# A change to a kernel

A Trainium2 kernel in raw Bass. Each change is traced through the code before it is run; then its result is given, and at the end why.

## The inputs

From the reference program:

~~~python
kernel_name = 'mk_macaron_d1_jaxref_r8_0ca6c4'
~~~

The reference program's inputs, by name, type and shape:

~~~text
L0_attn_x: float32 [8, 512, 128]
L0_attn_Wq: float32 [128, 128]
L0_attn_bq: float32 [128]
L0_attn_Wk: float32 [128, 128]
L0_attn_bk: float32 [128]
L0_attn_Wv: float32 [128, 128]
L0_attn_bv: float32 [128]
L0_attn_gamma: float32 [128]
L0_attn_beta: float32 [128]
L0_ffn_ln_gamma: float32 [128]
L0_ffn_ln_beta: float32 [128]
L0_ffn_router_w: float32 [8, 128]
L0_ffn_gate_up_w: float32 [8, 768, 128]
L0_ffn_down_w: float32 [8, 128, 384]
L0_ffn_shared_gate_up_w: float32 [256, 128]
L0_ffn_shared_down_w: float32 [128, 128]
~~~

## The kernel

This version passes the check below. Parts that the changes do not touch are left out, as marked.

~~~python
import itertools
from collections import namedtuple
from contextlib import ExitStack
import concourse.bass as bass
from concourse import mybir
F32 = mybir.dt.float32
BF16 = mybir.dt.bfloat16
I32 = mybir.dt.int32
ALU = mybir.AluOpType
ACT = mybir.ActivationFunctionType
AX_X = mybir.AxisListType.X
P = 128
D = 128
NT = 32
TB = 4
STEPS = 8
GROUPS = ((3, 3, 2), (7, 1))
LISTS = ((2, 3, 6, 8), (3, 5, 6, 7, 8))
NG = sum(len(g) for g in GROUPS)
FIRST_CHAINS = (0, 1, 2, 3, 5, 8)
LATE = (3,)
EMPTY_AT = ()
RING, XRING = STEPS, 4
NE = 8
FF = 384
FC = FF // P
XW = D + 1
RESULTS = 2 * NT * P
YB = 12
EPS = 1e-5
SCALE = 128 ** -0.5
SLOPE = 0.01
TAKEN = -3.0e38
TAKEN_BELOW = -2.9e38
RSQRT_SEED = float(0x5F3759DF)
KTOP = 32
NSTEP = 3
def sums(counts):
    return tuple(itertools.accumulate(counts, initial=0))
SPARE = NE - 1
Phase = namedtuple("Phase", "layer group steps at lo hi blocks first last")
def phases():
    group = 0
    for layer in range(2):
        for lo, end in itertools.pairwise(sums(GROUPS[layer])):
            listed, at = 0, lo
            for to in (n for n in LISTS[layer] if lo < n <= end):
# ... lines 48 to 52 left out
PHASE = tuple(phases())
PHASES = len(PHASE)
FLUSHES = sums(p.last for p in PHASE)
FIRST = sums(p.blocks for p in PHASE)
STEPS_OF = tuple(p.steps for p in PHASE if p.last)
REGION = tuple(TB * n * P + P for n in STEPS_OF)
ROWS = tuple(NE * r + SPARE * P for r in REGION)
ROW0 = sums(ROWS)
GROUP_ROWS = -(-ROW0[-1] // NG)
MOST_B = max(p.blocks for p in PHASE)
Turn = namedtuple("Turn", "a A J p mixed searched routed")
def turns():
    searched = [[None] * EMPTY_AT.count(s) + [s] for s in range(STEPS)]
    a = [None, None, *itertools.chain(*searched), None, None]
    of = [(a[n], a[n - 1], a[n - 2], None if n + 1 == len(a) or a[n + 1] in LATE else a[n + 1]) for n in range(2, len(a))]
    for n, t in enumerate(of):
        yield Turn(*t, *(sum(u[k] is not None for u in of[:n + 1]) for k in (1, 0, 2)))
TURNS = tuple(turns())
ALONE = (0,) + LATE
LAST_G = STEPS_OF[-1]
RUNS = (0, FIRST[len(LISTS[0])], FIRST[-1])
WEAVE = {
    "sp": """
        8 3 2 14 2 2 8 5 35 z1 8 50 z1 7 26 z2 58 5 10 2 4 60 4 2 z1 6 z1 2 z1 3 z6""",
    "pe": """
        z4 1 2 1 1 z1 1 2 z4 1 3 3 z1 2 4 2 9 z1 1 4 2 4 z1 1 4 3 4 z1 2 4 2 4 z1 2 106 3 z1 3 z1 17 3 z1 3 3 3 4 12 3 z1 3 6 1 7 12 4 3 8 z1 21 3 z1 3 z1 3 4
        7 z2 1 z1 3 4 z1 4 z1 3 4 11 1 z1 1 z1 1 1 z5 3 1 3 z1 1 3 4 z1 3 z1 3 4 12 1 z1 1 z1 3 4 z1 4 z1 3 2 8 z2 2 z2 2 19 4 3 6 z1 23 4 3 2 z2""",
    "act": """
        z11 1 2 1 z4 2 2 z6 1 z4 1 5 3 3 z4 6 3 z4 1 4 3 z4 1 6 3 1 11 4 66 z3 3 2 z1 3 9 z3 3 3 z5 1 2 3 9 z3 3 3 z5 3 z4 1 5 10 z3 3 3 2 z4 1 z3 17 z3 3 3
        z1 2 z1 2 5 z8 3 z1 1 z1 2 z8 6 z1 3 8 z8 2 1 1 z1 1 z8 1 z2 1 z7 2 z1 2 z1 1 2 z8 5 z1 3 9 z8 3 z1 1 z1 2 z8 6 z1 3 7 z14 2 1 10 z3 4 3 3 z4 15 2 1
        z1 3 3 3 7 5 6""",
    "dve": """
        z51 1 z3 1 z1 1 z6 1 z14 1 z7 1 z2 1 z1 1 z68 2 z9 1 z7 1 z13 1 z9 1 z4 1 z1 1 z10 1 z14 1 z13 2 z4 1 z1 1 z10 1 z10 1 z4 1 z1 1 z5 1 z2 18 z3 1 z5 1
        z4 1 z7 1 z11 1 1 z1 1 z3 1 z2 1 z3 1 z9 1 z8 1 z11 1 z4 1 z4 1 z3 1 z3 1 z3 1 z7 1 z13 1 1 1 z4 1 z4 1 z7 1 z6 1 z3 1 z9 1 z17 1 z12 1 z3 1 1 z5 1
        z12 1 z3 1 z3 1 z1 1 z6 1 z5 1 z8 1 z13 1 z28 1 z3 1 z4 1 z5 1 z7 1 z7 1 1 z89 2 z9 1 z32 1 z3 1 z4 1 z4 1 z8 1 z3 1 z4 1 z13 1 z40 1 1 1 z5 1 z6 1
        z46 1 z17 1 z2 1 z4 1 z10 1 z2 1 1 z23 1 z1 1 z19 1 1 z2 1 z14 4 z25 1 z16 2 z5 2 z2 30 z7 2 z7 2 z7 3 z7 2 z7 1 z7 1 z8""",
    "pool": """
        z20 1 1 z2 1 z1 1 z2 2 2 z2 4 z1 2 z1 2 z1 3 2 z1 1 z1 2 z1 2 1 1 2 z1 2 2 2 2 z1 4 4 4 4 4 3 5 z1 2 4 4 4 2 2 z1 28 18 6 z1 4 z1 4 z1 2 2 z1 6 8 z1 2
        2 z2 2 1 z2 1 z8 6 4 z1 2 2 2 z2 2 2 z1 6 z1 2 2 1 z5 1 z2 1 5 z1 2 4 2 z1 8 z1 2 2 4 2 z1 1 5 z3 2 6 3 5 z1 4 4""",
}
VALUES, AFTER, AFTER_LATE, PICKS, SHARED, SHARED_LATE = 9, 13, 12, 19, 26, 31
def block_parts(ahead=True):
    for e in range(NE):
        yield e, 4
    for lo, hi in itertools.pairwise(RUNS):
        down = lo
        if ahead:
            yield lo, 0
        for B in range(lo, hi):
            if not ahead:
                yield B, 0
            elif B + 1 < hi:
                yield B + 1, 0
            yield B, 1
            if B > lo and B in FIRST:
                yield B - 1, 3
                down = B
            yield B, 2
            upto = B if B + 1 in FIRST else B - 1
            while down < upto:
                yield down, 3
                down += 1
        yield hi - 1, 3
class Weave:
    def __init__(self, name, kinds, make, ahead=True):
        counts = [[0] * int(w[1:]) if w[0] == "z" else [int(w)] for w in WEAVE[name].split()]
        self.counts = itertools.chain(*counts)
        self.parts = (p for p in block_parts(ahead) if p[1] in kinds)
        self.make = make
    def __call__(self):
        for _ in range(next(self.counts)):
            self.make(*next(self.parts))
    def rest(self):
        assert next(self.counts, None) is None
        for p in self.parts:
            self.make(*p)
def macaron(nc, x, wq, bq, wk, bk, wv, bv, ga, ba, gf, bf, rw, guw, dnw, sguw, sdnw, out, xs, yt):
    ctx = ExitStack()
    with ctx:
        def sb(name, shape, dt=F32):
            return ctx.enter_context(nc.sbuf_tensor(name, shape, dt))
        def sem(name):
            return ctx.enter_context(nc.semaphore(name))
        def bank(name):
            return ctx.enter_context(nc.psum_tensor(name, [P, TB, P], F32))
        ps_g = bank("ps_g0"), bank("ps_g1")
        ps_u, ps_h = bank("ps_u"), bank("ps_h")
        ps_x, ps_y = bank("ps_x"), bank("ps_y")
        w0, w1 = bank("w0"), bank("w1")
        weight_banks = ps_g[0], ps_u, ps_h, ps_x, ps_y, ps_g[1]
        ps_lg = w1[:, 0, 0:TB * NE].rearrange("p (t e) -> p t e", e=NE)
        ps_pf = w1[:, 1, 0:(TB + 1) * NE].rearrange("p (t e) -> p t e", e=NE)
        def ff(t):
            return t[:, 0:FC, :].rearrange("p c f -> p (c f)")
        ident = sb("ident", [P, P])
        upper = sb("upper", [P, P], BF16)
        ones = sb("ones", [P, P], BF16)
        one_f = sb("one_f", [P, P])
        first_w = sb("first_w", [P, NE])
        region0 = sb("region0", [P, NG, NE])
        blk_no = sb("blk_no", [P, MOST_B])
        blk_row = sb("blk_row", [P, MOST_B])
        result_no = sb("result_no", [P, NT, 2], I32)
        pads = sb("pads", [P, NE + SPARE, XW])
        ga_b, ba_b, bv_b = (sb(n, [P, D]) for n in ("ga_b", "ba_b", "bv_b"))
        bq_c, bk_c, gf_c, bf_c = (sb(n, [P, 1]) for n in ("bq_c", "bk_c", "gf_c", "bf_c"))
        raw_gu = sb("raw_gu", [P, NE, 2 * FC, D])
        raw_dn = sb("raw_dn", [P, NE, FF])
        raw_sm = sb("raw_sm", [P, 6, P])
        raw_rw = sb("raw_rw", [NE, D])
        gu_t = sb("gu_t", [P, NE, 2 * FF])
        dn_t = sb("dn_t", [P, NE, FF])
        sm_t = sb("sm_t", [P, 6, P])
        rw_t = sb("rw_t", [P, NE])
        sg_t, su_t, sd_t, wq_t, wk_t, wv_t = (sm_t[:, n, :] for n in range(6))
        xres = sb("xres", [P, NT, D])
        lg_all = sb("lg_all", [P, NT, NE])
        oh_all = sb("oh_all", [P, 2, NT, NE])
        m1_all = sb("m1_all", [P, NT])
        gates = sb("gates", [P, 2, NT])
        run = sb("run", [P, NE])
        bn6 = sb("bn6", [P, NT, 6])
        mv = sb("mv", [P, NT, 2])
        var_e = sb("var_e", [P, NT])
        rstd = sb("rstd", [P, NT])
        nw_t = sb("nw_t", [P, NT])
        nmr = sb("nmr", [P, NT])
        zz = [sb(f"zz{n}", [P, TB, 2, XW]) for n in range(RING)]
        nz_t = sb("nz_t", [P, TB, P])
        sel = sb("sel", [P, 2 * TB + 1, NE], BF16)
        pos = sb("pos", [P, TB, NE])
        r8 = sb("r8", [P, TB, NE])
        r8b = sb("r8b", [P, TB, NE])
        r16 = sb("r16", [P, 2, TB, NE])
        f4 = sb("f4", [P, TB])
        s_idx = [sb(f"s_idx{n}", [P, 2, TB], I32) for n in range(RING)]
        sg = sb("sg", [P, TB * P])
        sh = sb("sh", [P, TB, P])
        yg = [sb(f"yg{n}", [P, TB, 2, D]) for n in range(2)]
        raw_gu_row = raw_gu[:].rearrange("p e c d -> p (e c d)")
        ends_of_yg = sums([TB * 2 * D] * LAST_G)
        yg_last = [raw_gu_row[:, lo:lo + TB * 2 * D].rearrange("p (t c d) -> p t c d", c=2, d=D) for lo in ends_of_yg[:-1]]
        blocks_at = sums([ends_of_yg[-1], 4 * FF, YB * D])[1:]
        h_t = raw_gu_row[:, blocks_at[0]:blocks_at[1]].rearrange("p (k f) -> p k f", k=4)
        yb = raw_gu_row[:, blocks_at[1]:blocks_at[2]].rearrange("p (k d) -> p k d", k=YB)
        xn = [sb(f"xn{n}", [P, TB, D]) for n in range(XRING)]
        xn_t = sb("xn_t", [P, TB, P])
        q_t = sb("q_t", [P, TB, P])
        k_t = sb("k_t", [P, TB, P])
        v = sb("v", [P, TB, D])
        sc = sb("sc", [P, TB, P])
        top = sb("top", [P, TB, KTOP])
        wk_s = sb("wk_s", [P, TB, P])
        nmax = sb("nmax", [P, TB])
        ex = sb("ex", [P, TB, P])
        pr = sb("pr", [P, TB, P])
        psum_p = sb("psum_p", [P, TB])
        rinv = sb("rinv", [P, TB])
        pr_t = sb("pr_t", [P, TB, P])
        o = sb("o", [P, TB, D])
        rr = sb("rr", [P, TB, D])
        rn = sb("rn", [P, TB, D])
        gt = sb("gt", [P, NT, NE])
        g4 = sb("g4", [P, 6, NT])
        cnt = sb("cnt", [P, NE], I32)
        full = sb("full", [P, NE], I32)
        nbk = sb("nbk", [P, NE])
        more = sb("more", [P, NE])
        skip = sb("skip", [P, NE])
        skip_of = sb("skip_of", [P, NE])
        lead = sb("lead", [P, 1])
        listed = sb("listed", [P, NE + 1])
        bend = sb("bend", [P, NE])
        upto = sb("upto", [P, NE + 1])
        cmpb = sb("cmpb", [P, MOST_B, NE])
        cmpb2 = sb("cmpb2", [P, MOST_B, NE])
        be = sb("be", [P, MOST_B])
        bs = sb("bs", [P, MOST_B])
        tab_w = sb("tab_w", [P, FIRST[-1]], I32)
        tab_r = sb("tab_r", [P, FIRST[-1]], I32)
        ends = sb("ends", [P, NG * NE], I32)
        xin = sb("xin", [P, 4, XW])
        idx = sb("idx", [P, YB], I32)
        ws = raw_dn[:].rearrange("p (k e) f -> p k (e f)", k=4)
        x_t = sb("x_t", [P, 2, P])
        sil = sb("sil", [P, 3, FF])
        ld_f, ld_c, ld_sm, ld_qkv, ld_dn = (sem(n) for n in ("ld_f", "ld_c", "ld_sm", "ld_qkv", "ld_dn"))
        ld_gu = [sem(f"ld_gu{n}") for n in range(2)]
        ld_x = [sem(f"ld_x{n}") for n in range(len(FIRST_CHAINS) - 1)]
        cst, pc, pad_z = sem("cst"), sem("pc"), sem("pad_z")
        wt_ps, wt_a, wt_v, wq_ps, wq_v = (sem(n) for n in ("wt_ps", "wt_a", "wt_v", "wq_ps", "wq_v"))
        bn1, ag1, bn2, ag2, bn3, ag3, nw, nw2, nd = (sem(n) for n in ("bn1", "ag1", "bn2", "ag2", "bn3", "ag3", "nw", "nw2", "nd"))
        z_done, ids = sem("z_done"), sem("ids")
        nzT_ps, nzT_sb, lg_ps, lg_sb = (sem(n) for n in ("nzT_ps", "nzT_sb", "lg_ps", "lg_sb"))
        shG, shU, sg_done, shh, shD, xr_done = (sem(n) for n in ("shG", "shU", "sg_done", "shh", "shD", "xr_done"))
        rc, sel_done, pf_ps = (sem(n) for n in ("rc", "sel_done", "pf_ps"))
        scat = [sem(f"scat{n}") for n in range(RING)]
        tl, tl_e, bl, ended, tab, gts, run0, padded = (
            sem(n) for n in ("tl", "tl_e", "bl", "ended", "tab", "gts", "run0", "padded"))
        cb = sem("cb")
        yld = [sem(f"yld{n}") for n in range(2)]
        yld_last = [[sem(f"yld_last{n}_{h}") for h in range(2)] for n in range(LAST_G)]
        xn_done, xnT_ps, xnT_sb, q_ps, q_sb, k_ps, k_sb, v_ps, v_sb = (
            sem(n) for n in ("xn_done", "xnT_ps", "xnT_sb", "q_ps", "q_sb", "k_ps", "k_sb", "v_ps", "v_sb"))
        s_ps, sc_sb, tk, nm_done, ex_done, pr_done, ri_done, prT_ps, prT_sb, o_ps = (
            sem(n) for n in ("s_ps", "sc_sb", "tk", "nm_done", "ex_done", "pr_done", "ri_done", "prT_ps", "prT_sb", "o_ps"))
        o_sb = sem("o_sb")
        lr_done, rr_done, rn_done, rg_done, x2_done = (sem(n) for n in ("lr_done", "rr_done", "rn_done", "rg_done", "x2_done"))
        out_st, spare = sem("out_st"), sem("spare")
        passed = {e: sem(f"passed_{n}") for e, n in (
            (nc.vector.engine, "dve"), (nc.gpsimd.engine, "pool"), (nc.sync.engine, "sp"))}
        xin_ld = [sem(f"xin_ld{k}") for k in range(4)]
        ws_ld = [sem(f"ws_ld{k}") for k in range(4)]
        yst = [sem(f"yst{k}") for k in range(YB)]
        xT_ps, xT_sb, g_ps, u_ps, sil_done, h_done, y_ps, y_sb, idx_cp = (
            sem(n) for n in ("xT_ps", "xT_sb", "g_ps", "u_ps", "sil_done", "h_done", "y_ps", "y_sb", "idx_cp"))
        CREDITS = [(xT_ps, 4), (idx_cp, 4), (xT_sb, 3), (g_ps, 5), (u_ps, 4), (sil_done, 4), (h_done, 5),
                   (y_ps, 8), (y_sb, 6), (shh, 1), (xr_done, 1), (prT_sb, 1), (pr_done, TB), (ex_done, TB),
                   (nm_done, 1), (o_ps, 1), (o_sb, 1), (v_sb, 1), (x2_done, 1), (rn_done, TB), (cb, 2 * 2 * TB)]
        ctx.enter_context(nc.allow_low_precision(reason="rows' numbers are whole and below 2**24, exact in float32"))
        block = ctx.enter_context(nc.Block())
        N_NW = 3 + 3 * NSTEP
        FIRST_NORMS = len(FIRST_CHAINS) - 1
        ROUTE_AT, AFTER_AT = TB, 2 * TB
        N_PICK = 11
        N_ROWS = 4
        N_RC = N_PICK + N_ROWS
        N_TOP = 2 * TB * (KTOP // 8)
        N_SCAT = 2 * TB * 16
        N_CB = 2 * TB
        def apart(eng):
            eng.sem_inc(passed[eng.engine], 1)
        chain_alone, chain_at, rows_before = {}, {}, {}
        c, n_x, n_z = FIRST_NORMS, 0, STEPS
        def alone(p):
            nonlocal c, n_x
            rows_before[c], chain_alone[p] = (n_x, n_z), c
            c, n_x = c + 1, n_x + 1
        for s, f in enumerate(TURNS):
            if f.a in ALONE:
                alone(f.a)
            if f.p is not None or f.J is not None:
                rows_before[c], chain_at[s] = (n_x, n_z), c
                c, n_x, n_z = c + 1, n_x + (f.p is not None), n_z + (f.J is not None)
        ps_us = (ps_u, ps_h)
        def stored_by(B, k):
            return 16 * len(range(k, B, YB))
        def last_results(eng, n, h):
            tile, k = (PHASE[-1].lo + n) * TB, h * (TB // 2)
            rows = yt[2 * P * (tile + k):2 * P * (tile + k + TB // 2)].rearrange("(t p c) d -> p t c d", p=P, c=2)
            eng.dma_start(yg_last[n][:, k:k + TB // 2], rows).then_inc(yld_last[n][h], 16)
        def last_output(eng, n, h):
            tile = (PHASE[-1].lo + n) * TB + h * (TB // 2)
            eng.wait_ge(cb, (STEPS + PHASE[-1].lo + n) * N_CB + 2 * N_CB + (h + 1) * TB)
            eng.dma_start(out[tile:tile + TB // 2].rearrange("t p d -> p t d"), xres[:, tile:tile + TB // 2, :]).then_inc(out_st, 16)
        @block.sync
        def _(sp):
            for s, n in CREDITS:
                sp.sem_inc(s, n)
            def tokens(lo, hi, s):
                sp.dma_start(xres[:, lo:hi, :], x[lo:hi].rearrange("t p d -> p t d")).then_inc(s, 16)
            chains = list(itertools.pairwise(FIRST_CHAINS))
            for n, (lo, hi) in enumerate(chains[:3]):
                tokens(lo * TB, hi * TB, ld_x[n])
            sp.wait_ge(ld_sm, 16 * 3)
            half = NE // 2
            sp.dma_start(raw_gu[:, 0:half], guw[0:half].rearrange("e (c p) d -> p e c d", p=P)).then_inc(ld_gu[0], 16)
            sp.dma_start(raw_dn[:], dnw.rearrange("e p f -> p e f")).then_inc(ld_dn, 16)
            for n, (lo, hi) in enumerate(chains[3:], 3):
                tokens(lo * TB, hi * TB, ld_x[n])
                if n == 3:
                    sp.dma_start(raw_gu[:, half:], guw[half:].rearrange("e (c p) d -> p e c d", p=P)).then_inc(ld_gu[1], 16)
            def fill_spare(g):
                at = ROW0[g] + NE * REGION[g]
                sp.dma_start(xs[at:at + SPARE * P].rearrange("(s p) d -> p s d", p=P), pads[:, NE:, :]).then_inc(spare, 16)
                turn()
            rows, offs = {}, {}
            def several(table, at, n, most):
                _, r = nc.values_load_multi_w_load_instructions(table[0:1, bass.ds(at, n)], [mybir.EngineType.SP], min_val=0, max_val=most,
                                                                skip_runtime_bounds_check_because="the tables are made on the chip from counts within these bounds")
                return r
            def bisect(B):
                return sum(B >= f for f in FIRST) - 1
            def begin(ph):
                sp.wait_ge(tab, ph + 1)
                apart(sp)
                if PHASE[ph].last:
                    sp.wait_ge(padded, FLUSHES[ph + 1] * (16 * NE))
                    apart(sp)
                    sp.wait_ge(spare, 16 * (PHASE[ph].group + 1))
                    apart(sp)
                for J in range(PHASE[ph].at, PHASE[ph].hi):
                    R = PHASE[ph].layer * STEPS + J
                    sp.wait_ge(scat[R % RING], (R // RING + 1) * N_SCAT)
                    apart(sp)
            def read(B, table, regs, most):
                many = min(4, FIRST[bisect(B) + 1] - B)
                regs.update(enumerate(several(table, B, many, most), B))
            def slot(B, part):
                k = B % 4
                ph = bisect(B)
                if part == 0:
                    if B == 0:
                        sp.wait_ge(wt_a, 1 + 2 * NE)
                        sp.wait_ge(wt_v, 1 + NE)
                    if B == FIRST[ph]:
                        begin(ph)
                        read(B, tab_r, rows, ROW0[-1] - P)
                    sp.wait_ge(idx_cp, B + 1)
                    sp.dma_start(xin[:, k, :], xs[bass.ds(rows.pop(B), P), :]).then_inc(xin_ld[k], 16)
                else:
                    if B == FIRST[ph]:
                        read(B, tab_w, offs, (NE - 1) * FF)
                    sp.wait_ge(u_ps, B + 1)
                    sp.dma_start(ws[:, k, :], gu_t[:].rearrange("p e f -> p (e f)")[:, bass.ds(offs.pop(B) * 2, 2 * FF)]).then_inc(ws_ld[k], 16)
                    if (B - FIRST[ph]) % 4 == 2 and B + 2 < FIRST[ph + 1]:
                        read(B + 2, tab_r, rows, ROW0[-1] - P)
                        read(B + 2, tab_w, offs, (NE - 1) * FF)
            turn = Weave("sp", (0, 1), slot, ahead=False)
            def fill_all(g):
                sp.wait_ge(ended, g + 1)
                apart(sp)
                for e in range(0, NE, 4):
                    at = several(ends, g * NE + e, 4, ROW0[-1] - P)
                    for n in range(4):
                        sp.dma_start(xs[bass.ds(at[n], P), :], pads[:, e + n, :]).then_inc(padded, 16)
                    turn()
            def stored(ph):
                for B in range(FIRST[ph + 1], FIRST[ph + 1] + YB):
                    sp.wait_ge(yst[B % YB], stored_by(FIRST[ph + 1], B % YB))
                    apart(sp)
            def results_of(tile):
                return yt[2 * P * tile:2 * P * (tile + TB)].rearrange("(t p c) d -> p t c d", p=P, c=2)
            def results(C, n, tile):
                sp.wait_ge(cb, C * N_CB + N_CB)
                apart(sp)
                sp.dma_start(yg[n][:], results_of(tile)).then_inc(yld[n], 16)
                turn()
            def output(C, tile):
                sp.wait_ge(cb, C * N_CB + 3 * N_CB)
                sp.dma_start(out[tile:tile + TB].rearrange("t p d -> p t d"), xres[:, tile:tile + TB, :]).then_inc(out_st, 16)
                turn()
            sp.wait_ge(pad_z, 1)
            sp.wait_ge(cst, 1)
            fill_spare(0)
            flushes = [ph for ph in range(PHASES) if PHASE[ph].last]
            for layer in range(2):
                here = [ph for ph in flushes if PHASE[ph].layer == layer]
                for ph in here:
                    if PHASE[ph].group:
                        fill_spare(PHASE[ph].group)
                    fill_all(PHASE[ph].group)
                for ph in here:
                    if ph == flushes[-1]:
                        break
                    stored(ph)
                    for J in range(PHASE[ph].lo, PHASE[ph].hi):
                        results(layer * STEPS + J, J % 2, J * TB)
                        if layer and J:
                            output(STEPS + J - 1, J * TB - TB)
            F = PHASE[-1].lo
            output(STEPS + F - 1, F * TB - TB)
            turn.rest()
            stored(PHASES - 1)
            for n in range(LAST_G):
                last_results(sp, n, 0)
            for n in range(LAST_G):
                last_output(sp, n, 0)
            sp.wait_ge(out_st, 16 * (STEPS + LAST_G))
            for k in range(YB):
                sp.wait_ge(yst[k], stored_by(FIRST[-1], k))
        @block.tensor
        def _(pe):
            pe.wait_ge(cst, 1)
# ... lines 427 to 432 left out
            def attention_weights():
                pe.wait_ge(ld_qkv, 16 * 3)
                pe.wait_ge(shh, STEPS + 1)
                prefixes_read(STEPS)
                for n in range(3):
                    t = pe.transpose(w1[:, n, :], raw_sm[:, 3 + n, :], ident[:])
                t.then_inc(wq_ps, 1)
            def prefixes_read(done):
                if done:
                    pe.wait_ge(rc, (done - 1) * N_RC + (N_PICK + 2))
            def turn_p(A, done, keyed):
                pe.wait_ge(pr_done, (A + 2) * TB)
                prefixes_read(done)
                pe.wait_ge(k_sb, keyed)
                pe.wait_ge(shh, done + 1)
                for k in range(TB):
                    t = pe.transpose(w1[:, k, :], pr[:, k, :], ident[:])
                t.then_inc(prT_ps, 1)
            def mix(A):
                pe.wait_ge(prT_sb, A + 2)
                pe.wait_ge(v_sb, A + 2)
                for k in range(TB):
                    t = pe.matmul(w1[:, k, :], pr_t[:, k, :], v[:, k, :], start=True, stop=True)
                t.then_inc(o_ps, 1)
            def turn_x(n, scored, done):
                pe.wait_ge(xn_done, (scored + 1) * TB)
                pe.wait_ge(xr_done, done + 1)
                if scored:
                    pe.wait_ge(sc_sb, scored)
                for k in range(TB):
                    t = pe.transpose(w0[:, k, :], xn[n][:, k, :], ident[:])
                t.then_inc(xnT_ps, 1)
            def turn_z(R, n, turned, valued, done):
                pe.wait_ge(z_done, (R + 1) * TB)
                prefixes_read(done)
                pe.wait_ge(o_sb, turned + 1)
                pe.wait_ge(v_sb, valued + 1)
                pe.wait_ge(shh, R + 1)
                for k in range(TB):
                    t = pe.transpose(w1[:, k, :], zz[n][:, k, 0, 0:D], ident[:])
                t.then_inc(nzT_ps, 1)
            def queries(p):
                pe.wait_ge(wq_v, 1)
                pe.wait_ge(xnT_sb, p + 1)
                pe.matmul(w0[:], wq_t, xn_t[:], start=True, stop=True).then_inc(q_ps, 1)
            def keys(p, R, done):
                pe.wait_ge(v_sb, p + 1)
                pe.wait_ge(shh, done + 1)
                if R is not None:
                    pe.wait_ge(lg_sb, R + 1)
                else:
                    prefixes_read(done)
                pe.matmul(w1[:], wk_t, xn_t[:], start=True, stop=True).then_inc(k_ps, 1)
            def logits(R):
                pe.wait_ge(nzT_sb, R + 1)
                for k in range(TB):
                    t = pe.matmul(ps_lg[:, k, :], nz_t[:, k, :], rw_t[:], start=True, stop=True)
                t.then_inc(lg_ps, 1)
            def values(a, done):
                pe.wait_ge(k_sb, a + 1)
                pe.wait_ge(o_sb, a + 1)
                prefixes_read(done)
                for k in range(TB):
                    t = pe.matmul(w1[:, k, :], xn_t[:, k, :], wv_t, start=True, stop=True)
                t.then_inc(v_ps, 1)
            def scores(a, done):
                pe.wait_ge(q_sb, a + 1)
                pe.wait_ge(k_sb, a + 1)
                pe.wait_ge(xr_done, done + 1)
                for k in range(TB):
                    t = pe.matmul(w0[:, k, :], q_t[:, k, :], k_t[:, k, :], start=True, stop=True)
                t.then_inc(s_ps, 1)
            def shared_up(R, a, p):
# ... lines 506 to 513 left out
                if a is None and p is None:
                    prefixes_read(R)
                pe.matmul(w0[:], sg_t, nz_t[:], start=True, stop=True).then_inc(shG, 1)
                pe.matmul(w1[:], su_t, nz_t[:], start=True, stop=True).then_inc(shU, 1)
            def prefixes(R, listed):
                pe.wait_ge(sel_done, R + 1)
                pe.wait_ge(shh, R + 2)
                pe.wait_ge(lg_sb, listed)
                pe.matmul(ps_pf, upper[:], sel[:, TB:, :], start=True, stop=False)
                for n in range(1, TB + 1):
                    t = pe.matmul(ps_pf, ones[:], sel[:, TB - n:2 * TB + 1 - n, :], start=False, stop=(n == TB))
                t.then_inc(pf_ps, 1)
            def shared_down(R):
                pe.wait_ge(shh, R + 2)
                for k in range(TB):
                    t = pe.matmul(w0[:, k, :], sh[:, k, :], sd_t, start=True, stop=True)
                t.then_inc(shD, 1)
            def expert(e):
# ... lines 532 to 546 left out
            def weights(B):
                return pe.value_load(tab_w[0:1, bass.ds(B, 1)], min_val=0, max_val=(NE - 1) * FF)
            def slot(B, part):
# ... lines 550 to 559 left out
                elif part == 1:
# ... lines 561 to 563 left out
                    for c in range(FC):
                        t = pe.matmul(ps_g[k][:, c, :], ws[:, k4, c * P:(c + 1) * P], x_t[:, k, :], start=True, stop=True)
                    t.then_inc(g_ps, 1)
                elif part == 2:
                    pe.wait_ge(h_done, B + 4)
                    for c in range(FC):
                        t = pe.matmul(ps_us[k][:, c, :], ws[:, k4, FF + c * P:FF + (c + 1) * P], x_t[:, k, :], start=True, stop=True)
                    t.then_inc(u_ps, 1)
                    held[B] = weights(B)
# ... lines 573 to 598 left out
            for f in TURNS:
# ... lines 600 to 602 left out
                R = None if J is None else STEPS + J
# ... lines 604 to 647 left out
        def _(act):
# ... lines 649 to 662 left out
            def expert(e):
                for n, to in ((0, gu_t[:, e, 0:FF]), (2, dn_t[:, e, :])):
                    use = 3 * e + n
                    act.wait_ge(wt_ps, 2 + use)
                    act.copy(to, ff(weight_banks[use % len(weight_banks)])).then_inc(wt_a, 1)
            def norm_x(p, chain):
                act.wait_ge(nd, chain + 1)
                if p >= XRING:
                    act.wait_ge(rr_done, p - XRING + 1)
                for k in range(TB):
                    act.activation(xn[p % XRING][:, k, :], xres[:, p * TB + k, :], ACT.Identity,
                                   bias=nmr[:, k:k + 1], scale=rstd[:, k:k + 1]).then_inc(xn_done, 1)
                    turn()
            def norm_z(R, tile, col, chain):
                act.wait_ge(nd, chain + 1)
                if R >= RING:
                    act.wait_ge(scat[R % RING], R // RING * N_SCAT)
                for k in range(TB):
                    src = xres[:, tile + k:tile + k + 1, :].broadcast_to([P, 2, D])
                    act.activation(zz[R % RING][:, k, :, 0:D], src, ACT.Identity,
                                   bias=nmr[:, col + k:col + k + 1], scale=rstd[:, col + k:col + k + 1]).then_inc(z_done, 1)
                    turn()
            def first_rows(R):
                norm_z(R, R * TB, R * TB, max(n for n in range(FIRST_NORMS) if FIRST_CHAINS[n] <= R))
            def turn_p(A):
                act.wait_ge(prT_ps, A + 1)
                act.copy(pr_t[:], w1[:]).then_inc(prT_sb, 1)
            def mix(A):
                act.wait_ge(o_ps, A + 2)
                act.wait_ge(ri_done, A + 1)
                if A:
                    act.wait_ge(rr_done, A)
                for k in range(TB):
                    t = act.activation(o[:, k, :], w1[:, k, :], ACT.Copy, scale=rinv[:, k:k + 1])
                t.then_inc(o_sb, 1)
            def turn_x(a):
                act.wait_ge(xnT_ps, a + 1)
                act.copy(xn_t[:], w0[:]).then_inc(xnT_sb, 1)
            def turn_z(R):
                act.wait_ge(nzT_ps, R + 1)
                act.activation(nz_t[:], w1[:], ACT.Identity, bias=bf_c[:], scale=gf_c[:]).then_inc(nzT_sb, 1)
            def queries(a):
                act.wait_ge(q_ps, a + 1)
                act.activation(q_t[:], w0[:], ACT.Identity, bias=bq_c[:]).then_inc(q_sb, 1)
            def keys(a):
                act.wait_ge(k_ps, a + 1)
                act.activation(k_t[:], w1[:], ACT.Identity, bias=bk_c[:]).then_inc(k_sb, 1)
            def logits(R, tile):
                act.wait_ge(lg_ps, R + 1)
                act.copy(lg_all[:, bass.ds(tile, TB), :], ps_lg).then_inc(lg_sb, 1)
            def scores(a):
                act.wait_ge(s_ps, a + 1)
                act.wait_ge(nm_done, a + 1)
                act.wait_ge(ex_done, (a + 1) * TB)
                act.copy(sc[:], w0[:]).then_inc(sc_sb, 1)
            def norm_r(A):
                act.wait_ge(nw2, A * (N_NW + 1) + (N_NW + 1))
                act.wait_ge(x2_done, A + 1)
                for k in range(TB):
                    act.activation(rn[:, k, :], rr[:, k, :], ACT.Identity,
                                   bias=nmr[:, AFTER_AT + k:AFTER_AT + k + 1], scale=rstd[:, AFTER_AT + k:AFTER_AT + k + 1]).then_inc(rn_done, 1)
                    turn()
            def shared(R):
                act.wait_ge(shG, R + 1)
                act.wait_ge(shh, R + 1)
                act.activation(sg[:], w0[:].rearrange("p t d -> p (t d)"), ACT.Silu).then_inc(sg_done, 1)
            def exps(a):
                act.wait_ge(nm_done, a + 2)
                act.wait_ge(pr_done, (a + 1) * TB)
                for k in range(TB):
                    act.activation(ex[:, k, :], sc[:, k, :], ACT.Exp, bias=nmax[:, k:k + 1], scale=SCALE).then_inc(ex_done, 1)
                    turn()
            def gates_of_layer(n):
                for k, count in ((0, 1), (1, 7)):
                    act.wait_ge(tl, n * 9 + count)
                    t, s = ((gt[:], gt[:]), (g4[:, 4, :], g4[:, 3, :]))[k]
                    act.activation(t, s, ACT.Exp).then_inc(tl_e, 1)
                    turn()
# ... lines 741 to 832 left out
        def _(dve):
            dve.memset(pads[:, :, 0:D], 0.0).then_inc(pad_z, 1)
            def expert(e):
                use = 3 * e + 1
                dve.wait_ge(wt_ps, 2 + use)
                dve.tensor_copy(gu_t[:, e, FF:2 * FF], ff(weight_banks[use % len(weight_banks)])).then_inc(wt_v, 1)
            def row(t):
                return t.rearrange("p t d -> p (t d)")
            def res(tile, k):
                return row(xres[:, bass.ds(tile + k, 1), :])
            def links(chain, at):
                n = [0]
                def link(ins, by=1):
                    n[0] += by
                    ins.then_inc(chain, by)
                    dve.wait_ge(chain, at + n[0])
                return link, n
            def stats(src, lo, bn, ag, at, turn=lambda: None):
                for k in range(TB):
                    dve.bn_stats(bn6[:, lo + k, :], src(k)).then_inc(bn, 1)
                    turn()
                for k in range(TB):
                    dve.wait_ge(bn, at + (k + 1))
                    apart(dve)
                    dve.bn_aggr(mv[:, lo + k, :], bn6[:, lo + k, :]).then_inc(ag, 1)
            def stats_before(a, tile):
                dve.wait_ge(cb, a * N_CB + 3 * N_CB)
                apart(dve)
                stats(lambda k: res(tile, k), 0, bn1, ag1, a * TB, turn)
            def stats_after(A):
                dve.wait_ge(rr_done, A + 1)
                apart(dve)
                stats(lambda k: rr[:, k, :], AFTER_AT, bn2, ag2, A * TB, turn)
            def stats_route(R, A, tile):
                dve.wait_ge(x2_done, A + 2)
                apart(dve)
                stats(lambda k: res(tile, k), ROUTE_AT, bn3, ag3, R * TB, turn)
            N_NORM = 2 + 3 * NSTEP
            def newton(n, chain, at, lo, mid, hi):
# ... lines 872 to 883 left out
                if n == 1:
                    u = dve.tensor_scalar(y.bitcast(I32), w.bitcast(I32), -0.5, RSQRT_SEED, ALU.mult, ALU.add)
                elif n % 3 == 2:
                    u = dve.scalar_tensor_tensor(t, y, -0.5, y, ALU.mult, ALU.mult)
# ... lines 888 to 894 left out
            def centre(lo, hi, done):
                dve.scalar_tensor_tensor(nmr[:, lo:hi], mv[:, lo:hi, 0], -1.0, rstd[:, lo:hi], ALU.mult, ALU.mult).then_inc(done, 1)
            def norms_after(n, A):
                if n == 0:
                    dve.wait_ge(ag2, A * TB + TB)
                if n < N_NORM:
                    newton(n, nw2, A * (N_NW + 1), AFTER_AT, AFTER_AT + TB, AFTER_AT + TB)
                else:
                    centre(AFTER_AT, AFTER_AT + TB, nw2)
            def first_stats(R):
                if R in FIRST_CHAINS:
                    dve.wait_ge(ld_x[FIRST_CHAINS.index(R)], 16)
                stats(lambda k: res(R * TB, k), R * TB, bn3, ag3, R * TB, turn)
            def first_norms(J, lo, hi):
                dve.wait_ge(ag3, hi)
                for m in range(N_NORM):
                    newton(m, nw, J * N_NW, lo, lo, hi)
                    turn()
                centre(lo, hi, nd)
                turn()
            def bc(t):
                return t.rearrange("p (t o) -> p t o", o=1).broadcast_to([P, TB, NE])
            def tokens(t):
                return t.rearrange("p (o e) -> p o e", o=1).broadcast_to([P, TB, NE])
# ... lines 919 to 951 left out
            def shared(R):
                dve.wait_ge(shU, R + 1)
                dve.wait_ge(sg_done, R + 1)
                dve.tensor_tensor(sh[:].rearrange("p t d -> p (t d)"), sg[:], w1[:].rearrange("p t d -> p (t d)"),
                                  ALU.mult).then_inc(shh, 1)
                turn()
# ... lines 958 to 972 left out
            def shared_joins(R, tile):
                dve.wait_ge(shD, R + 1)
                xr = xres[:, bass.ds(tile, TB), :]
                dve.scalar_tensor_tensor(xr, w0[:], 0.5, xr, ALU.mult, ALU.add).then_inc(xr_done, 1)
                turn()
            def gates_of_layer(l):
                chained, n = links(tl, l * 9)
                def link(ins):
                    chained(ins)
                    turn()
# ... lines 983 to 997 left out
            def region(g):
                return row(region0[:, bass.ds(g, 1), :])
            def region_ends(g):
                dve.tensor_copy(ends[:, bass.ds(g * NE, NE)], run[:]).then_inc(ended, 1)
# ... lines 1002 to 1006 left out
                def link(ins):
                    chained(ins)
                    turn()
                bn = blk_no[:, 0:nb].rearrange("p (b o) -> p b o", o=1).broadcast_to([P, nb, NE])
                def every(t):
                    return t.rearrange("p (o e) -> p o e", o=1).broadcast_to([P, nb, NE])
# ... lines 1013 to 1051 left out
            def start_group(g):
                dve.tensor_copy(run[:], region(g)).then_inc(run0, 1)
                dve.wait_ge(run0, g + 1)
            def combine(C, n, tile):
                dve.wait_ge(yld[n], (C - n) * 8 + 16)
                join(C, yg[n], tile)
            def join(C, y, tile):
                for c in range(2):
                    for k in range(TB):
                        if c:
                            dve.wait_ge(cb, C * N_CB + (2 * N_CB + k + 1))
                        joined(y, tile, c, k)
                        turn()
            def joined(y, tile, c, k):
                dve.scalar_tensor_tensor(res(tile, k), y[:, k, c, :], gates[:, c, bass.ds(tile + k, 1)],
                                         res(tile, k), ALU.mult, ALU.add).then_inc(cb, 1)
            def last_joins(n, h):
                J = PHASE[-1].lo + n
                dve.wait_ge(yld_last[n][h], 16)
                for c in range(2):
                    for k in range(h * (TB // 2), (h + 1) * (TB // 2)):
                        if c:
                            dve.wait_ge(cb, (STEPS + J) * N_CB + 2 * N_CB + h * (TB // 2) + k + 1)
                        joined(yg_last[n], J * TB, c, k)
            def leaky(A, n):
                dve.wait_ge(o_sb, A + 2)
                dve.scalar_tensor_tensor(o[:], o[:], SLOPE, o[:], ALU.mult, ALU.max).then_inc(lr_done, 1)
                dve.wait_ge(lr_done, A + 1)
                dve.wait_ge(rn_done, A * TB + TB)
                dve.tensor_tensor(rr[:], o[:], xn[n][:], ALU.add).then_inc(rr_done, 1)
                turn()
            def values(a):
                dve.wait_ge(v_ps, a + 1)
                dve.wait_ge(o_ps, a + 1)
                dve.tensor_tensor(v[:], w1[:], bv_b[:].rearrange("p (o d) -> p o d", o=1).broadcast_to([P, TB, D]),
                                  ALU.add).then_inc(v_sb, 1)
            def search(a, between):
                n = 0
                dve.wait_ge(sc_sb, a + 1)
                apart(dve)
                for r in range(KTOP // 8):
                    at = a * N_TOP + 2 * TB * r
                    src = wk_s if r else sc
                    eight = slice(8 * r, 8 * r + 8)
                    for k in range(TB):
                        if r:
                            dve.wait_ge(tk, at + (k + 1 - TB))
                            apart(dve)
                        dve.max(top[:, k, eight], src[:, k, :]).then_inc(tk, 1)
                        between(n)
                        n += 1
                    for k in range(TB):
                        dve.wait_ge(tk, at + (k + 1))
                        apart(dve)
                        dve.match_replace(wk_s[:, k, :], top[:, k, eight], src[:, k, :], TAKEN).then_inc(tk, 1)
                        between(n)
                        n += 1
                    if r == 0:
                        dve.tensor_scalar(nmax[:], top[:, :, 0], -SCALE, None, ALU.mult).then_inc(nm_done, 1)
            def probabilities(a):
                for k in range(TB):
                    dve.wait_ge(tk, a * N_TOP + (N_TOP - TB + k + 1))
                    dve.wait_ge(ex_done, a * TB + (TB + k + 1))
                    dve.scalar_tensor_tensor(pr[:, k, :], wk_s[:, k, :], TAKEN_BELOW, ex[:, k, :], ALU.is_lt, ALU.mult,
                                             accum_out=psum_p[:, k:k + 1]).then_inc(pr_done, 1)
                    turn()
                dve.wait_ge(pr_done, a * TB + 2 * TB)
                dve.reciprocal(rinv[:], psum_p[:]).then_inc(ri_done, 1)
                dve.wait_ge(ri_done, a + 1)
            def slot(B, part):
                if part == 4:
                    expert(B)
                    return
                k4, k = B % 4, B % 2
                dve.wait_ge(u_ps, B + 5)
                dve.wait_ge(sil_done, B + 5)
                dve.wait_ge(y_ps, B + 5)
                dve.tensor_tensor(h_t[:, k4, :], sil[:, B % 3, :], ff(ps_us[k]), ALU.mult).then_inc(h_done, 1)
            turn = Weave("dve", (2, 4), slot)
            def route(R):
                tile = R * TB
                for m in range(N_PICK + 1):
                    pick(m, R, tile)
                shared(R)
                for m in range(N_ROWS):
                    rows(m, R, s_idx[R % RING], tile)
                after_step(0, R)
                shared_joins(R, tile)
            def first_chain(n):
                lo, hi = FIRST_CHAINS[n], FIRST_CHAINS[n + 1]
                for J in range(lo, hi):
                    first_stats(J)
                first_norms(n, lo * TB, hi * TB)
            first_chain(0)
            dve.wait_ge(wt_ps, 1)
            dve.tensor_copy(rw_t[:], ps_lg[:, 0, :]).then_inc(wt_v, 1)
            turn()
            dve.wait_ge(cst, 1)
            start_group(0)
            for R in range(STEPS):
                if R + 1 in FIRST_CHAINS[:-1]:
                    first_chain(FIRST_CHAINS.index(R + 1))
                route(R)
            dve.wait_ge(ld_c, 16 * 5)
            dve.wait_ge(wq_ps, 1)
            dve.tensor_copy(sm_t[:, 3:6, :], w1[:, 0:3, :]).then_inc(wq_v, 1)
            turn()
            gates_of_layer(0)
            dve.wait_ge(gts, 1)
            def norms(n, J, p, R):
                if n == 0:
                    for b, ag in ((p, ag1), (R, ag3)):
                        if b is not None:
                            dve.wait_ge(ag, b * TB + TB)
                lo, hi = 0 if p is not None else ROUTE_AT, ROUTE_AT + TB if R is not None else ROUTE_AT
                if n == N_NORM:
                    centre(lo, hi, nd)
                    return
                if n == 1:
                    if p is not None:
                        dve.wait_ge(xn_done, rows_before[J][0] * TB)
                    dve.wait_ge(z_done, rows_before[J][1] * TB)
                newton(n, nw, J * N_NW, lo, ROUTE_AT, hi)
            def before(p):
                combine(p, p % 2, p * TB)
                stats_before(p, p * TB)
            def rows_now(p):
                for m in range(N_NORM + 1):
                    norms(m, chain_alone[p], p, None)
                    turn()
            for s, f in enumerate(TURNS):
                a, A, Jr, p = f[:4]
                if a in ALONE:
                    before(a)
                    rows_now(a)
                if p is not None:
                    before(p)
                R, rt = (None, None) if Jr is None else (STEPS + Jr, Jr * TB)
                after = AFTER if a is not None else AFTER_LATE
                if R is not None:
                    stats_route(R, Jr, rt)
                def between(m):
                    if m <= N_NORM and s in chain_at:
                        norms(m, chain_at[s], p, R)
                    if m == VALUES and a is not None:
                        values(a)
                    if m == after and A is not None:
                        leaky(A, A % XRING)
                    if m == after + 1 and A is not None:
                        stats_after(A)
                    if after + 2 <= m <= after + 2 + N_NORM and A is not None:
                        norms_after(m - (after + 2), A)
                    if PICKS <= m <= PICKS + N_PICK and R is not None:
                        pick(m - PICKS, R, rt)
                    if m == (SHARED if a is not None else SHARED_LATE) and R is not None:
                        shared(R)
                    turn()
                if a is not None:
                    search(a, between)
                    probabilities(a)
                else:
                    for m in range(N_TOP):
                        between(m)
                if R is not None:
                    for m in range(N_ROWS):
                        rows(m, R, s_idx[R % RING], rt)
                    shared_joins(R, rt)
                if Jr is not None:
                    after_step(1, Jr)
            gates_of_layer(1)
            dve.wait_ge(gts, 2)
            for J in range(PHASE[-1].lo):
                combine(STEPS + J, J % 2, J * TB)
            turn.rest()
            for n in range(LAST_G):
                for h in range(2):
                    last_joins(n, h)
        @block.gpsimd
        def _(pool):
            pool.memset(upto[:], 0.0)
            pool.memset(listed[:], 0.0)
            pool.memset(sel[:], 0.0).then_inc(pc, 1)
            pool.memset(one_f[:], 1.0).then_inc(pc, 1)
            pool.memset(ones[:], 1.0).then_inc(pc, 1)
            pool.wait_ge(pc, 3)
            pool.affine_select(out=ident[:], in_=one_f[:], compare_op=ALU.is_equal, fill=0.0, base=0,
                               pattern=[[-1, P]], channel_multiplier=1)
            pool.affine_select(out=upper[:], in_=ones[:], compare_op=ALU.is_ge, fill=0.0, base=-1,
                               pattern=[[1, P]], channel_multiplier=-1)
            def count(t, pattern, base=0, rows=0):
                return pool.iota(t, pattern=pattern, base=base, channel_multiplier=rows, allow_small_or_imprecise_dtypes=True)
            count(first_w[:], [[-1, NE]], NE)
            for g in range(NG):
                count(region0[:, g, :], [[REGION[g], NE]], ROW0[g])
            count(blk_row[:], [[P, MOST_B]])
            count(blk_no[:], [[1, MOST_B]])
            count(result_no[:], [[2 * P, NT], [1, 2]], 0, 2)
            count(pads[:, :, D].bitcast(I32), [[P, NE + SPARE]], RESULTS, 1).then_inc(pc, 1)
            pool.wait_ge(pc, 4)
            pool.nop().then_inc(cst, 1)
            def wide(t):
                return t[:].rearrange("p (o d) -> p o d", o=1).broadcast_to([P, TB, D])
            def number(R, n, tile):
                pool.wait_ge(rc, R * N_RC + N_RC)
                apart(pool)
                pool.tensor_copy(zz[n][:, :, :, D].bitcast(I32), result_no[:, tile:tile + TB, :]).then_inc(ids, 1)
                pool.wait_ge(ids, R + 1)
                apart(pool)
            def scatter(n, turn=lambda: None):
                for k in range(TB):
                    for c in range(2):
                        pool.indirect_dma_start(xs, bass.IndirectOffsetOnAxis(s_idx[n][:, c, k:k + 1], 0),
                                                zz[n][:, k, c, :], None).then_inc(scat[n], 16)
                        turn()
            def attended(A, tile):
                pool.wait_ge(rn_done, A * TB + 2 * TB)
                pool.tensor_tensor(rn[:], rn[:], wide(ga_b), ALU.mult).then_inc(rg_done, 1)
                pool.wait_ge(rg_done, A * 2 + 1)
                pool.tensor_tensor(rn[:], rn[:], wide(ba_b), ALU.add).then_inc(rg_done, 1)
                pool.wait_ge(rg_done, A * 2 + 2)
                xr = xres[:, bass.ds(tile, TB), :]
                pool.tensor_tensor(xr, xr, rn[:], ALU.add).then_inc(x2_done, 1)
                turn()
            def slot(B, part):
                k4, ky = B % 4, B % YB
                if part == 0:
                    pool.wait_ge(xT_ps, B + 5)
                    if B >= YB:
                        pool.wait_ge(yst[ky], stored_by(B, ky))
                    apart(pool)
                    pool.tensor_copy(idx[:, ky:ky + 1], xin[:, k4, D:D + 1].bitcast(I32)).then_inc(idx_cp, 1)
                else:
                    pool.wait_ge(y_sb, B + 7)
                    pool.wait_ge(idx_cp, B + 5)
                    apart(pool)
                    pool.indirect_dma_start(yt, bass.IndirectOffsetOnAxis(idx[:, ky:ky + 1], 0),
                                            yb[:, ky, :], None).then_inc(yst[ky], 16)
            turn = Weave("pool", (0, 3), slot)
            for R in range(STEPS):
                number(R, R % RING, R * TB)
                turn()
                scatter(R % RING, turn)
            pool.wait_ge(ld_c, 16 * 5)
            for a, A, J, *_ in TURNS:
                if A is not None:
                    attended(A, A * TB)
                if J is not None:
                    number(STEPS + J, J % RING, J * TB)
                    turn()
                    scatter(J % RING, turn)
            turn.rest()
def kernel(L0_attn_x, L0_attn_Wq, L0_attn_bq, L0_attn_Wk, L0_attn_bk, L0_attn_Wv, L0_attn_bv, L0_attn_gamma,
           L0_attn_beta, L0_ffn_ln_gamma, L0_ffn_ln_beta, L0_ffn_router_w, L0_ffn_gate_up_w, L0_ffn_down_w,
           L0_ffn_shared_gate_up_w, L0_ffn_shared_down_w):
    import numpy as np
    import concourse.bacc as bacc
    from concourse.bass_utils import run_bass_kernel_spmd
    nc = bacc.Bacc("TRN2", target_bir_lowering=False, num_devices=1)
    given = dict(x=np.ascontiguousarray(L0_attn_x).reshape(NT, P, D), wq=L0_attn_Wq, bq=L0_attn_bq, wk=L0_attn_Wk,
                 bk=L0_attn_bk, wv=L0_attn_Wv, bv=L0_attn_bv, ga=L0_attn_gamma, ba=L0_attn_beta, gf=L0_ffn_ln_gamma,
                 bf=L0_ffn_ln_beta, rw=L0_ffn_router_w, guw=L0_ffn_gate_up_w, dnw=L0_ffn_down_w,
                 sguw=L0_ffn_shared_gate_up_w, sdnw=L0_ffn_shared_down_w)
    arrays = {f"in_{n}": np.ascontiguousarray(a) for n, a in given.items()}
    args = [nc.dram_tensor(n, a.shape, mybir.dt.from_np(a.dtype), kind="ExternalInput").ap() for n, a in arrays.items()]
    out = nc.dram_tensor("out", (NT, P, D), F32, kind="ExternalOutput").ap()
    xs = nc.dram_tensor("rows", (NG * GROUP_ROWS, XW), F32).ap()
    yt = nc.dram_tensor("results", (RESULTS + (NE + SPARE) * P, D), F32).ap()
    macaron(nc, *args, out, xs, yt)
    r = run_bass_kernel_spmd(nc, [arrays], core_ids=[0])
    return r.results[0]["out"].reshape(L0_attn_x.shape)
~~~

## The check

Each version is built for the chip and then run in the instruction-level simulator with its race detector on. The run must end, and the outputs must be finite and agree with the reference within bounds. A version can fail by a data race, a semaphore race, a deadlock, NaN or inf, wrong values, a read of memory that it has not written, or a refusal by the build. The simulator fills memory that was never written with NaN and refuses most reads of bytes that still belong to an earlier tile.

## Change 1, to the kernel above

~~~diff
--- before.py
+++ after.py
@@ -236,6 +236,7 @@
         ws = raw_dn[:].rearrange("p (k e) f -> p k (e f)", k=4)
         x_t = sb("x_t", [P, 2, P])
         sil = sb("sil", [P, 3, FF])
+        still = sb("still", [P, 2, 350], I32)
         ld_f, ld_c, ld_sm, ld_qkv, ld_dn = (sem(n) for n in ("ld_f", "ld_c", "ld_sm", "ld_qkv", "ld_dn"))
         ld_gu = [sem(f"ld_gu{n}") for n in range(2)]
         ld_x = [sem(f"ld_x{n}") for n in range(len(FIRST_CHAINS) - 1)]
@@ -258,7 +259,7 @@
             sem(n) for n in ("s_ps", "sc_sb", "tk", "nm_done", "ex_done", "pr_done", "ri_done", "prT_ps", "prT_sb", "o_ps"))
         o_sb = sem("o_sb")
         lr_done, rr_done, rn_done, rg_done, x2_done = (sem(n) for n in ("lr_done", "rr_done", "rn_done", "rg_done", "x2_done"))
-        out_st, spare = sem("out_st"), sem("spare")
+        out_st, spare, rested = sem("out_st"), sem("spare"), sem("rested")
         passed = {e: sem(f"passed_{n}") for e, n in (
             (nc.vector.engine, "dve"), (nc.gpsimd.engine, "pool"), (nc.sync.engine, "sp"))}
         xin_ld = [sem(f"xin_ld{k}") for k in range(4)]
@@ -1251,6 +1252,12 @@
             pool.nop().then_inc(cst, 1)
             def wide(t):
                 return t[:].rearrange("p (o d) -> p o d", o=1).broadcast_to([P, TB, D])
+            rests = itertools.count()
+            def apart_in_time():
+                n = next(rests)
+                if n >= 2:
+                    pool.wait_ge(rested, n - 1)
+                pool.iota(still[:, n % 2, :], pattern=[[1, 350]], base=0, channel_multiplier=0).then_inc(rested, 1)
             def number(R, n, tile):
                 pool.wait_ge(rc, R * N_RC + N_RC)
                 apart(pool)
@@ -1262,6 +1269,8 @@
                     for c in range(2):
                         pool.indirect_dma_start(xs, bass.IndirectOffsetOnAxis(s_idx[n][:, c, k:k + 1], 0),
                                                 zz[n][:, k, c, :], None).then_inc(scat[n], 16)
+                        if in_turns:
+                            apart_in_time()
                         turn()
             def attended(A, tile):
                 pool.wait_ge(rn_done, A * TB + 2 * TB)
@@ -1286,12 +1295,16 @@
                     apart(pool)
                     pool.indirect_dma_start(yt, bass.IndirectOffsetOnAxis(idx[:, ky:ky + 1], 0),
                                             yb[:, ky, :], None).then_inc(yst[ky], 16)
+                    if in_turns:
+                        apart_in_time()
             turn = Weave("pool", (0, 3), slot)
+            in_turns = False
             for R in range(STEPS):
                 number(R, R % RING, R * TB)
                 turn()
                 scatter(R % RING, turn)
             pool.wait_ge(ld_c, 16 * 5)
+            in_turns = True
             for a, A, J, *_ in TURNS:
                 if A is not None:
                     attended(A, A * TB)
~~~

### Trace

1. The diff, hunk by hunk.
   - Hunk 1 adds SBUF tensor `still`, `[P, 2, 350]` I32, 2 x 350 x 4 = 2800 bytes per partition.
   - Hunk 2 adds semaphore `rested`.
   - Hunk 3 adds a counter `rests` and `apart_in_time()`: a wait on `rested` and an iota into `still[:, n % 2, :]`, with increment 1.
   - Hunk 4 calls it after each scatter DMA when `in_turns` is true.
   - Hunk 5 calls it after each result DMA in pool `slot` part 3 when `in_turns` is true, sets `in_turns = False` before the first-layer loop and `True` after `pool.wait_ge(ld_c, 16 * 5)`.

2. Does `still` fit? Per partition the limit is 224 KiB less 16 KiB, which is about 208 KiB. The sum, in order of declaration:
   - `ident`, `upper`, `ones`, `one_f`: 1536. `first_w` 32, `region0` 4 x 8 x 4 = 128, `result_no` 256, `pads` 15 x 129 x 4 = 7740, three `_b` 1536, four `_c` 16. Running: 11244.
   - `raw_gu` 24576, `raw_dn` 12288, `raw_sm` 3072, `raw_rw` 512, `gu_t` 24576, `dn_t` 12288, `sm_t` 3072, `rw_t` 32, `xres` 16384. Running: 108044.
   - `lg_all` 1024, `oh_all` 2048, `m1_all` 128, `gates` 256, `run` 32, `bn6` 768, `mv` 256, four of 128: 5024. Running: 113068.
   - `zz` 8 x 4128 = 33024, `nz_t` 2048, `sel` 144, `pos`/`r8`/`r8b` 384, `r16` 256, `f4` 16, `s_idx` 256, `sg` and `sh` 4096. Running: 153292.
   - `yg` 8192, `xn` 8192, `xn_t`/`q_t`/`k_t`/`v`/`sc` 10240, `top` 512, `wk_s` 2048, `nmax` 16, `ex`/`pr` 4096, `psum_p`/`rinv` 32, `pr_t`/`o`/`rr`/`rn` 8192. Running: 194812.
   - `gt` 1024, `g4` 768, six `[P, NE]` 192, `lead` 4, `listed` 36, `bend` 32, `upto` 36, `ends` 128, `xin` 2064, `idx` 48, `x_t` 1024, `sil` 4608. Running: 204776.
   - `ws`, `h_t`, `yb`, `yg_last` are views and cost nothing.

3. The terms that depend on block counts: `blk_no`, `blk_row`, `cmpb`, `cmpb2`, `be`, `bs` take 80 bytes per `MOST_B`, and the two tables 8 bytes per `FIRST[-1]`. The body of `phases` is left out, so these are estimates. A step yields 4 tiles x 2 choices = 8 blocks of rows, and a group can need 7 partly filled ones more. The one-phase group of steps 3 to 6 then gives 24 + 7 = 31, and all groups give 31 + 31 + 23 + 63 + 15 = 163. That is 2480 + 1304 = 3784, total 208560. With `still`: 211360. Rounding each tensor up to 32 bytes adds about 368: 211728, which leaves about 1264 bytes. The total fits under the limit, though closely, and rests on the estimated block counts.

4. Does one more semaphore fit? Loads 12, `cst`/`pc`/`pad_z` 3, weights 5, norms 9, `z_done`/`ids` 2, logits 4, shared 6, `rc` row 3, `scat` 8, tail 8, `cb` 1, `yld` 2, `yld_last` 2 (`LAST_G` is 1), attention 9 + 10 + 1 + 5, `out_st`/`spare` 2, `passed` 3, `xin_ld` 4, `ws_ld` 4, `yst` 12, slot 9. The sum is 124, and 125 with `rested`. The Trainium skill's overview gives 256 hardware semaphores per NeuronCore, of which some are reserved, so there is likely room.

5. Is the iota legal? The destination `still[:, n % 2, :]` has shape `[P, 350]`, and the pattern `[[1, 350]]` yields 350 elements. It is int32 in SBUF, starts at byte 0 or 1400 of the tensor (a multiple of 4), and holds values 0 to 349. `count(result_no[:], ...)` writes an int32 tensor too, with the imprecise-dtype flag that float outputs need. An int32 destination has no imprecision to allow. GpSimd is the engine for iota, and no PSUM is touched. Nothing reads `still`, so unwritten bytes cannot reach anything.

6. Does the name `in_turns` resolve? `scatter` and `slot` are closures in the pool function, and `in_turns` is a local of that same function, so they read its current value. The first call of either is `turn()` or `scatter` in the first `for R in range(STEPS)`, after `in_turns = False`. `apart_in_time` is defined before `scatter`, and `itertools` is imported. No unbound name occurs.

7. Do the waits on `rested` meet? n = 0: no wait, writes half 0, count becomes 1. n = 1: no wait, half 1, count 2. n = 2: `wait_ge(rested, 1)`, met by iota 0, and half 0 is rewritten. n = 3: waits 2, met by iotas 0 and 1. The scatter calls give 8 turns x 8 = 64 iotas, and part 3 adds at most one per block, about 163. In the middle, n = 100 waits 99, which is iotas 0 to 98, so iota 98, the last writer of half 0, is finished. The last trip has the same form. Every awaited increment comes from an instruction already issued on the same queue, which never waits on a later one. No deadlock comes from here.

8. Could the wait for n - 1 be met by iota n - 1 in place of iota n - 2? At that moment n increments have been issued and n - 1 are needed. The Trainium skill's GPSIMD page says consecutive Pool instructions are no barrier between cores. However, it also says an instruction completes only when all eight cores are done, and each core takes its own instructions in FIFO order. If iota n - 1 is complete on every core, each core has passed iota n - 2. Hence counts rise in instruction order, and no other engine increments `rested`. The existing `pool.wait_ge(idx_cp, B + 5)` has the same form, with later copies already issued by the weave. Overlap of iotas n - 1 and n is harmless: they write separate halves.

9. What do the neighbours see? Before each iota stands an indirect DMA that reads `s_idx`, `zz`, `idx` or `yb`; the iota touches none of these. After it stands `turn()`, whose `slot` begins with its own waits, or the next DMA, whose operands were gated earlier by `rc` and `ids` waits. The iota increments neither `scat` nor `yst`, so `(R // RING + 1) * N_SCAT` with 2 x 4 x 16 = 128 per step still holds, and `stored_by` is unchanged. No wait was removed or moved.

10. Can the delay open a race or a cycle elsewhere? The Pool stream keeps its order: every wait it had stands at the same place relative to its DMAs. Other engines wait on `scat`, `yst`, `x2_done` and `idx_cp` by count, so they merely wait longer. `WEAVE["pool"]` entries are consumed once per `turn()`, and the number of `turn()` calls is unchanged, so the assert in `rest()` sees the same count. Semaphore users hold their credits as before.

11. Weighing. No wrong value, unordered access or unmet wait was found. The riskiest new access is the rewrite of `still[:, n % 2, :]` by iota n over iota n - 2, closed by `pool.wait_ge(rested, n - 1)` together with in-order completion. The remaining doubt is the SBUF total, about 1.2 KiB under the limit on estimated block counts. The forecast is that the version passes, only somewhat differently timed.

Verdict before the run: it passes the check (chance of passing: 90 in 100).

### Result

The version passed the check.

## Why change 1 passed

A near version failed with a data race:

~~~text
RaceCondition: Single-core race (core 0)
WRITE(still) without proper synchronization with prior op WRITE(still) which is Pool instruction #211, but this WRITE is only synchronized with Pool instructions through #208.
Prior Instruction I-18393 :  PL Iota out=[dt.int32@still_set:[[350, 128], [1, 350]]] pattern=[[1, 350]] base=0 channel_multiplier=0 
Current Instruction I-18404 :  PL Iota out=[dt.int32@still_set:[[350, 128], [1, 350]]] pattern=[[1, 350]] base=0 channel_multiplier=0 
~~~

From that version to this one:

~~~diff
--- before.py
+++ after.py
@@ -237,5 +237,5 @@
         x_t = sb("x_t", [P, 2, P])
         sil = sb("sil", [P, 3, FF])
-        still = sb("still", [P, 350], I32)
+        still = sb("still", [P, 2, 350], I32)
         ld_f, ld_c, ld_sm, ld_qkv, ld_dn = (sem(n) for n in ("ld_f", "ld_c", "ld_sm", "ld_qkv", "ld_dn"))
         ld_gu = [sem(f"ld_gu{n}") for n in range(2)]
@@ -260,5 +260,5 @@
         o_sb = sem("o_sb")
         lr_done, rr_done, rn_done, rg_done, x2_done = (sem(n) for n in ("lr_done", "rr_done", "rn_done", "rg_done", "x2_done"))
-        out_st, spare = sem("out_st"), sem("spare")
+        out_st, spare, rested = sem("out_st"), sem("spare"), sem("rested")
         passed = {e: sem(f"passed_{n}") for e, n in (
             (nc.vector.engine, "dve"), (nc.gpsimd.engine, "pool"), (nc.sync.engine, "sp"))}
@@ -1253,6 +1253,10 @@
             def wide(t):
                 return t[:].rearrange("p (o d) -> p o d", o=1).broadcast_to([P, TB, D])
+            rests = itertools.count()
             def apart_in_time():
-                pool.iota(still[:], pattern=[[1, 350]], base=0, channel_multiplier=0)
+                n = next(rests)
+                if n >= 2:
+                    pool.wait_ge(rested, n - 1)
+                pool.iota(still[:, n % 2, :], pattern=[[1, 350]], base=0, channel_multiplier=0).then_inc(rested, 1)
             def number(R, n, tile):
                 pool.wait_ge(rc, R * N_RC + N_RC)
~~~

The place where this could most easily have broken is the repeated write of `still`, since each call of `apart_in_time` writes scratch bytes that an earlier call wrote. The near version had one buffer and a bare `pool.iota(still[:], ...)` with no increment. Its message reports Iota I-18404 writing `still` after Iota I-18393, Pool instruction #211, while the later write is synchronized only through #208. The rule, from the message, is that Pool queue order alone does not order two writes of the same bytes, even when both come from Pool.

Here each iota carries `.then_inc(rested, 1)`, and from n = 2 on `pool.wait_ge(rested, n - 1)` stands before it. Iota n rewrites the half that iota n - 2 wrote. n - 1 increments cover iotas 0 to n - 2, so that write is complete. Iota n - 1 may still run, but it owns the other half through `n % 2`. Only these iotas increment `rested`. Removing the wait while keeping two halves would likely bring back the same kind of report; not run. `still` is never read, so values cannot suffer. That the simulator passes this version settles nothing about a chip.

The trace in hindsight. The forecast was right. Steps 7 and 8 decided it: the count of `rested` and its in-order completion close the rewrite of each half, the pair that the near version left open. Step 2 is false in "`region0` 4 x 8 x 4 = 128": `NG` is 3 + 2 = 5, so it is 160 bytes. Its "`ends` 128" is also 160. The known sum is then 204840, not 204776. Step 3 inherits this: on its estimates "total 208560" becomes 208624, "With `still`: 211360" becomes 211424, and the rounding, recounted with `still` (2800 to 2816), adds 384 and not "about 368", so the rounded 211728 becomes 211808, leaving about 1,000 bytes, not "about 1264". Step 3 rests on block counts from the left-out body of `phases`. The result settles that `still` fits and that the build accepts the int32 iota. The semaphore count of 124 recounts correctly.

To carry over. When repeated Pool instructions write a scratch buffer, check that each rewrite stands behind an explicit drain or waits for a completion count covering the last writer of the same bytes. With two halves, a count one short of the iotas issued is enough when only they increment it and they complete in order.
